# A change to a kernel

A Trainium2 kernel in raw Bass. Each change is traced through the code before it is run; then its result is given, and at the end why.

## The inputs

From the reference program:

~~~python
kernel_name = 'mk_hybrid_d1_jaxref_r8_c4e386'
~~~

The reference program's inputs, by name, type and shape:

~~~text
L0_attn_a_x: float32 [8, 512, 128]
L0_attn_a_W: float32 [400, 128]
L0_attn_b_Wq: float32 [128, 128]
L0_attn_b_Wk: float32 [128, 128]
L0_attn_b_Wv: float32 [128, 128]
L0_attn_b_Wgamma: float32 [128, 16]
L0_attn_b_Wf: float32 [128, 16]
L0_attn_b_Wg1: float32 [128, 8]
L0_attn_b_Wg2: float32 [8, 128]
L0_attn_b_Wo: float32 [128, 128]
L0_attn_b_norm_w: float32 [128]
L0_ffn_w_red: float32 [128, 16]
L0_ffn_wg: float32 [8, 16]
L0_ffn_w1: float32 [8, 128, 512]
L0_ffn_b1: float32 [8, 512]
L0_ffn_w2: float32 [8, 512, 128]
L0_ffn_b2: float32 [8, 128]
~~~

## The kernel

This version passes the check below. Parts that the changes do not touch are left out, as marked.

~~~python
from contextlib import ExitStack
import concourse.bass as bass
from concourse import mybir
F32 = mybir.dt.float32
BF16 = mybir.dt.bfloat16
I32 = mybir.dt.int32
ALU = mybir.AluOpType
ACT = mybir.ActivationFunctionType
AX = mybir.AxisListType
RMAX = bass.bass_isa.ReduceOp.max
P = 128
B, T, C = 8, 512, 128
H, HD = 16, 8
# ... lines 14 to 43 left out
CH = 8
NCH = T // CH
EPS_K = 1e-12
def attention(nc, x, xin, W, fs, keep, w_red, wg, b1, b2):
    with ExitStack() as ctx:
        def sb(name, shape, dt=F32):
            return ctx.enter_context(nc.sbuf_tensor("a_" + name, shape, dt))
# ... lines 51 to 56 left out
        wn = sb("wn", [P, 4, C])
# ... lines 58 to 134 left out
        TURN, QK, VALUES, SUMS, DECAY = 4, 6, 9, 15, 22
# ... lines 136 to 141 left out
        def _(sp):
# ... lines 143 to 145 left out
            def features(bb, k):
                for c, done in enumerate(("split_hi", "split_mid", "split_lo")):
                    sp.wait_ge(s[done], 2 * bb + 2)
                    for t, at in enumerate((Q_AT, K_AT)):
                        sp.dma_start(scratch[k, t, :, at[c], :],
                                     parts[:, t, c, :].unsqueeze(1).broadcast_to([P, len(range(NPARTS)[at[c]]), T]))\
# ... lines 152 to 187 left out
        def _(pool):
            st = 0
            def step(ins):
                nonlocal st
                st += 1
                ins.then_inc(s["c_step"], 1)
                pool.wait_ge(s["c_step"], st)
# ... lines 195 to 198 left out
            pool.wait_ge(s["c_step"], st)
# ... lines 200 to 206 left out
            pool.wait_ge(s["c_step"], st)
# ... lines 208 to 213 left out
            pool.wait_ge(s["c_step"], st)
# ... lines 215 to 225 left out
            pool.wait_ge(s["c_step"], st)
            pool.sem_inc(s["consts"], 1)
            def values_off(bb, k, j, first=False):
# ... lines 229 to 236 left out
                pool.tensor_tensor(
                    vo[:, vo_at(j, j + 1):vo_at(j, j + 1) + n, :, :],
                    vd[:, k, j, :, :].unsqueeze(1).broadcast_to([P, n, NP, 18]),
                    reach[:, :, j, j:NM - 1].rearrange("p a i -> p i a").unsqueeze(3)
                    .broadcast_to([P, n, NP, 18]), ALU.mult).then_inc(s["vo_done"], 1)
# ... lines 242 to 263 left out
            def add_half(b, k, hf):
                step = 5 * (2 * b + hf)
                pool.wait_ge(s["fin_step"], step + 3)
                pool.tensor_tensor(y[:, :, :, :], acc[:, :, :, 0:HD],
                                   rnorm[:, :, :].unsqueeze(3).broadcast_to([P, 16, 2, HD]), ALU.mult)\
# ... lines 269 to 354 left out
        def _(act):
            act.dma_start(wn[:, 0:3, :], W[0:3 * C, :].rearrange("(j p) c -> p j c", p=P)).then_inc(s["w_in"], 16)
            act.dma_start(wn[0:H, 3, :], W[3 * C:3 * C + H, :]).then_inc(s["w_in"], 16)
            act.wait_ge(s["w_in"], 32)
            act.activation(sq[:, :], wn[:, 0, :], ACT.Square, accum_out=wss[:, 0:1]).then_inc(s["guard_step"], 1)
            act.activation(dia_sb[:, 0, 0:C], wn[:, 1, :], ACT.Square, accum_out=wss[:, 1:2]).then_inc(s["guard_step"], 1)
# ... lines 361 to 364 left out
            def turned(bb):
                act.wait_ge(s["xnT_ps"], bb + 1)
                act.wait_ge(s["v_ps"], bb)
                act.activation(xnT[:, :], M0[:, :], ACT.Copy).then_inc(s["xnT_sb"], 1)
            def split_high(bb, t):
                act.wait_ge(s["qk_ps"], 2 * bb + t + 1)
                act.wait_ge(s["parts_out"], 96 * bb)
                act.activation(parts[:, t, 0, :], (M0, M1)[t][:, :], ACT.Copy).then_inc(s["split_hi"], 1)
            def split_mid(bb, t):
                act.wait_ge(s["split_rest"], 2 * bb + t + 1)
                act.activation(parts[:, t, 1, :], rest[:, t, :], ACT.Copy).then_inc(s["split_mid"], 1)
            def values(bb, k, q, first=False):
# ... lines 377 to 382 left out
                for par in range(2):
                    lo, hi = L * par, L * par + L
                    act.activation(
                        vd[lo:hi, k, 4 * q:4 * q + 4, :, 9 * par:9 * par + HD],
                        (M0, M1)[q][lo:hi, 0:288].rearrange("p (m c) -> p m c", c=72)[:, :, 0:64]
                        .rearrange("p m (a d) -> p m a d", d=HD), ACT.Copy).then_inc(s["v_sb"], 1)
# ... lines 389 to 417 left out
            def off_copy(b, hf):
# ... lines 419 to 421 left out
                act.activation(off_sb[:, hf, :], pOff[:, :], ACT.Copy).then_inc(s["off_done"], 1)
# ... lines 423 to 462 left out
            act.activation(here[:, 1:NM, :], here[:, 0:1, :].broadcast_to([KC, NM - 1, P]), ACT.Copy)\
                .then_inc(s["consts"], 1)
            act.activation(there[:, :, 1:NM, :], there[:, :, 0:1, :].broadcast_to([KC, NP, NM - 1, L]), ACT.Copy)\
# ... lines 466 to 483 left out
        def _(dve):
# ... lines 485 to 535 left out
            dve.tensor_scalar(wn[:, 0, :], wn[:, 0, :], guard[:, 1:2], None, ALU.mult).then_inc(s["w_scaled"], 1)
            def normalize(bb, first=False):
# ... lines 538 to 540 left out
                for i in range(TT):
                    j = TT * bb + i
                    dve.tensor_scalar(xn[:, i, :], x[:, bass.ds(j, 1), :].rearrange("p a c -> p (a c)"),
                                       mv[:, bass.ds(j, 1), 0:1].rearrange("p a c -> p (a c)"),
                                       rstd[:, 0, bass.ds(j, 1)], ALU.subtract, ALU.mult).then_inc(s["xn_done"], 1)
# ... lines 546 to 588 left out
            def reach_sums(bb):
# ... lines 590 to 594 left out
                dve.tensor_tensor(reach[:, :, :, :], b_cum[:, :, :].unsqueeze(2).broadcast_to([P, NP, NM, NM]),
                                  tail[:, :, :].unsqueeze(3).broadcast_to([P, NP, NM, NM]), ALU.add)\
# ... lines 597 to 617 left out
            def finish(b, k, hf, part):
# ... lines 619 to 627 left out
                if part == 0:
                    et = e_tok[:, k, :].rearrange("p (a x) -> p a x", x=4)[:, :, 2 * hf:2 * hf + 2].unsqueeze(3)\
                        .broadcast_to([P, 16, 2, 9])
# ... lines 631 to 635 left out
                if part == 3:
                    dve.tensor_tensor(y[:, :, :, :], acc[:, :, :, 0:HD],
                                      rnorm[:, :, :].unsqueeze(3).broadcast_to([P, 16, 2, HD]), ALU.mult)\
                        .then_inc(s["fin_step"], 1)
                if part == 4:
                    xs = x[:, bass.ds(TT * b, TT), :].rearrange("p i (a c) -> p (i a) c", c=32)[:, :, 16 * hf:16 * hf + 16]
# ... lines 642 to 716 left out
        def _(pe):
# ... lines 718 to 724 left out
            for j in range(3):
                pe.transpose(M0[:, P * j:P * j + P], wn[:, j, :], ident[:, :])
            pe.transpose(M0[:, 384:400], wn[0:H, 3, :], ident[0:H, 0:H]).then_inc(s["guard_step"], 1)
# ... lines 728 to 766 left out
            def decay_sums(bb, m):
# ... lines 768 to 780 left out
                pe.matmul(M[:, :].rearrange("p (a t) -> p a t", t=L), ident_b[:, :],
                          never[:, :].unsqueeze(1).broadcast_to([P, NP, L]), start=False, stop=True)\
                    .then_inc(s["decay_ps"], 1)
            def scores(b, k, n):
# ... lines 785 to 790 left out
                for Q in range(4):
                    p = 2 * Q + hf
                    at = L * (end - first) * (Q % 2)
                    for par in range(2):
                        lo, hi = L * par, L * par + L
                        ins = pe.matmul(pS[lo:hi, 2 * (n % 2) + Q // 2, at:at + L * (end - first)],
# ... lines 797 to 799 left out
            def attend(b, k, n):
# ... lines 801 to 813 left out
                for i in range(first, end):
                    for Q in range(4):
                        p = 2 * Q + hf
                        lo, hi = 32 * Q, 32 * Q + 18
                        wi = w[:, Q, L * (i - first):L * (i - first) + L]
# ... lines 819 to 889 left out
def experts(nc, x, xs_dram, ys_dram, s, keep, f, w_red, wg, w1, b1, w2, b2, out):
    with ExitStack() as ctx:
        def sb(name, shape, dt=F32):
            return ctx.enter_context(nc.sbuf_tensor(f"f{f}_" + name, shape, dt))
# ... lines 894 to 908 left out
        before = keep["before"]
# ... lines 910 to 970 left out
        def _(sp):
# ... lines 972 to 978 left out
            def ffn(f):
                sp.wait_ge(s["til_step"], 9 * f + 1)
                for e in range(E):
                    end = sp.value_load(fill[0:1, e:e + 1], min_val=0, max_val=(E - 1) * AREA + B * T)
                    sp.dma_start(xs_dram[f][bass.ds(end, ST), :].rearrange("(p a) c -> p (a c)", p=P),
# ... lines 984 to 987 left out
                def load(r, q):
                    j = SLOTS * r + q
                    g = NS * f + j
                    row = sp.value_load(rows[0:1, bass.ds(j, 1)], min_val=0, max_val=SPARE_ROW)
# ... lines 992 to 997 left out
                    sp.dma_start(xs[:, q, :, :], xs_dram[f][bass.ds(row, ST), :]
# ... lines 999 to 1001 left out
                    sp.dma_start(w1s[:, q, :], w1[bass.ds(e, 1), :, :].rearrange("e p f -> p (e f)"))\
# ... lines 1003 to 1005 left out
                    sp.dma_start(w2s[:, q, :, :], w2[bass.ds(e, 1), :, :].rearrange("e (k p) d -> p (e k) d", p=P))\
                        .then_inc(ws_in[q], 16)
                    sp.dma_start(bias[:, q, :], biasT[:, bass.ds(e, 1), :].rearrange("p e k -> p (e k)")).then_inc(ws_in[q], 16)
# ... lines 1009 to 1029 left out
        def _(pool):
            def ffn(f):
# ... lines 1032 to 1034 left out
                for i in range(NT):
# ... lines 1036 to 1038 left out
                    pool.indirect_dma_start(xs_dram[f][:, :], bass.IndirectOffsetOnAxis(ap=pos[:, i:i + 1], axis=0),
                                            xa[:, i, :], None).then_inc(s["scat_done"], 16)
                def give_back(r, q):
                    pool.wait_ge(s["o_sb"], NS * f + SLOTS * r + q + 1)
                    pool.sem_inc(s["give"], 1)
                    for a in range(NC2):
                        pool.indirect_dma_start(ys_dram[f][:, :], bass.IndirectOffsetOnAxis(ap=who[:, q, a:a + 1], axis=0),
# ... lines 1046 to 1053 left out
        def _(act):
# ... lines 1055 to 1057 left out
            def ffn(f):
                act.wait_ge(s["f_consts"], 1)
                act.activation(grid(oh, 0)[:, :, 0], area_at[:, :], ACT.Copy).then_inc(s["carry"], 1)
# ... lines 1061 to 1064 left out
                def turned(g):
# ... lines 1066 to 1069 left out
                    act.activation(rT[:, g % 2, :], (bA, bB)[g % 2][:, :], ACT.Copy).then_inc(s["rT_sb"], 1)
                def carry(g):
# ... lines 1072 to 1075 left out
                    act.activation(grid(oh, g + 1)[:, :, 0], grid(cinc, g)[:, :, tiles_of(g)], ACT.Copy).then_inc(s["carry"], 1)
# ... lines 1077 to 1087 left out
                def x_copy(r, q, late=True):
# ... lines 1089 to 1092 left out
                    act.activation(xsT[:, q % 2, :], bA[:, 0:ST], ACT.Copy).then_inc(s["x_sb"], 1)
# ... lines 1094 to 1116 left out
        def _(dve):
# ... lines 1118 to 1166 left out
            def choose(g):
# ... lines 1168 to 1170 left out
                tb = top[:, at].unsqueeze(2).broadcast_to([P, n, E])
# ... lines 1172 to 1177 left out
                dve.tensor_tensor(hit[:, at, :], hit[:, at, :], pref[:, :].unsqueeze(1).broadcast_to([P, n, E]),
# ... lines 1179 to 1184 left out
                dve.tensor_tensor(grid(oh, g)[:, :, 1:], pref[:, :].unsqueeze(2).broadcast_to([P, E, n]),
                                  first[:, at].unsqueeze(1).broadcast_to([P, E, n]), ALU.is_equal)\
# ... lines 1187 to 1205 left out
            def tiles():
# ... lines 1207 to 1216 left out
                step(dve.tensor_tensor(more[:, :, :], total.unsqueeze(2).broadcast_to([P, E, nk]), k_at[:, :, :],
# ... lines 1218 to 1221 left out
                step(dve.tensor_tensor(past[:, :, :], tile_at[:, :].unsqueeze(2).broadcast_to([P, NS, E]),
                                       ends[:, :].unsqueeze(1).broadcast_to([P, NS, E]), ALU.is_ge))
                step(dve.tensor_tensor(past_r[:, :, :], past[:, :, :],
                                       rest_e[:, :].unsqueeze(1).broadcast_to([P, NS, E]), ALU.mult))
# ... lines 1226 to 1401 left out
def delta_rule(nc, x, row_in, counted, Wq, Wk, Wv, Wgamma, Wf, Wg1, Wg2, Wo, norm_w):
    with ExitStack() as ctx:
        def sb(name, shape, dt=F32):
            return ctx.enter_context(nc.sbuf_tensor("d_" + name, shape, dt))
# ... lines 1406 to 1413 left out
        for n in """cc_step c_consts stat_done rstd_step rstd_ready cw_in cn_done
            p_ps p_sb kp_done kd_ps gp_ps fg_in v_in knorm_sq knorm_step
            fg_sig decay_step prod_done sums_done qk_red w_step kpp_sb chain fetched act_step po_mul sum_ps o_red o_last
            gate_sig wo_step ot_ps oy_ps ost_step o_rstd o_sqrt ost_done""".split():
            s[n] = sem("d_" + n)
        (k_in, k_in_0), (q_in, q_in_0), (cs_ps, cs_ps_0) = counted
        og_done = [sem(f"og_done{k}") for k in range(2)]
        cq_out, cf_out = ([sem(f"{n}{k}") for k in range(2)] for n in ("cq_out", "cf_out"))
        o_out = [(cq_out[k], 8 * B) for k in range(2)] + [(cf_out[k], 16 * B) for k in range(2)]
        ident = sb("ident", [P, P])
        ones = sb("ones", [P, P])
        stats = sb("stats", [P, NT, 6])
        mv = sb("mv", [P, NT, 2])
        rstd = sb("rstd", [P, 4, NT])
        wqkv = sb("wqkv", [P, 3, C])
        wfg = sb("wfg", [P, 2 * H + HD])
        wg2 = sb("wg2", [2 * H + HD, C])
        wo = sb("wo", [P, C])
        nw = sb("nw", [P, 1])
        wo_c = sb("wo_c", [P, C])
        og = sb("og", [P, 3, T])
        eps_ln = sb("eps_ln", [P, 1])
        gate = sb("gate", [P, B, T])
        Q = sb("Q", [P, HD, CH, NCH])
        K = sb("K", [P, HD, CH, NCH])
        W = sb("W", [P, HD, CH, NCH])
        V = sb("V", [P, HD, CH, NCH])
        fg = sb("fg", [P, 2, T])
        alpha = sb("alpha", [P, T])
        beta = sb("beta", [P, T])
        G = sb("G", [P, CH, CH + 1, NCH])
        LL = sb("LL", [P, CH, CH, NCH])
        QQ = sb("QQ", [P, CH, CH, NCH])
        pb_d = sb("pb_d", [P, CH * HD * NCH])
        pb_p = sb("pb_p", [P, CH * HD * NCH])
        cn = pb_d[:, 0:2 * T].rearrange("p (k i c) -> p k i c", k=2, c=C)
        act3 = (og, pb_d[:, 2 * T:5 * T].rearrange("p (i t) -> p i t", t=T))
        cT = (pb_p[:, 0:T], pb_p[:, T:2 * T])
        fgl = (pb_p[0:2 * H, 2 * T:3 * T], pb_p[0:2 * H, 3 * T:4 * T])
        O = LL[:, :, :, :].rearrange("p j i c -> p (j i c)").rearrange("p (d t) -> p d t", t=T)
        og_flat = og[:, :, :].rearrange("p i t -> p (i t)")
        n_pu = HD * CH * (HD + 1)
        pu = og_flat[:, 0:2 * n_pu].rearrange("p (a v j k) -> p a v j k", a=2, v=HD, j=CH)
        ahead = og_flat[:, 2 * n_pu:2 * n_pu + 4 * CH * HD].rearrange("p (a i x) -> p a i x", a=2, i=2)
        g_flat = G[:, :, :, :].rearrange("p j i c -> p (j i c)")
        ob_a = g_flat[:, n_pu:n_pu + B * T // 2].rearrange("p (b t) -> p b t", b=B)
        ob_b = g_flat[:, n_pu + B * T // 2:n_pu + 3 * B * T // 4].rearrange("p (b t) -> p b t", b=B)
# ... lines 1461 to 1466 stand in the diff
        omv = sb("omv", [P, NT, 2])
        ors = sb("ors", [P, 2, NT])
        c0 = psum("c0", [P, T])
        c1 = psum("c1", [P, T])
        c2 = psum("c2", [P, T])
        c3 = psum("c3", [P, T])
        c4 = psum("c4", [P, T])
        c5 = psum("c5", [P, T])
        c6 = psum("c6", [P, T])
        c7 = psum("c7", [P, T])
        S = [t[:, 0:HD * HD].rearrange("p (v k) -> p v k", k=HD) for t in (c0, c1)]
        X = [t[:, 0:HD * CH].rearrange("p (v j) -> p v j", j=CH) for t in (c2, c3)]
        block = ctx.enter_context(nc.Block())
        def item(kind, b):
            at = 5 * b + 1 + ("q", "T", "k", "v", "f").index(kind)
            if kind == "T":
                return at - 5 if b else 0
            return at - 1 if b == B - 1 and kind != "q" else at
        def bank(kind, b):
            return (c0, c1, c2)[item(kind, b) % 3]
        N_ITEMS = item("f", B - 1) + 1
        pick = LL[:, :, :, :].rearrange("p j i c -> p (j i c)")[:, 0:2 * P - H]
        kd_in = [G[:, :, :, :].rearrange("p j i c -> p (j i c)")[:, 2304 * k:2304 * k + 2304] for k in range(2)]
        kd_sum = ((c3[:, :], 0), (c4[:, :], 512), (c6[:, :], 1024), (c7[:, 0:256], 1536), (c5[:, :], 1792))
        rn_of = W[:, :, :, :].rearrange("p d j c -> p (d j c)")
        N_KK = 5
        QK = [(j, lo, min(4, j + 1 - lo)) for j in range(CH) for lo in range(0, j + 1, 4)]
        banks = (c0, c1, c2, c3, c4, c5, c6, c7)
        def slot(k):
            return (c0, c1, c2, c5, c6, c7)[k // 2][:, 256 * (k % 2):256 * (k % 2) + 256]
        def qk_total(k, n):
            return slot(k)[:, 0:NCH * n].rearrange("p (i c) -> p i c", c=NCH)
        KW = [(i, lo, min(4, CH - lo)) for i in range(CH - 1) for lo in range(i, CH, 4)]
        PIECES = [("qk",) + p for p in QK] + [("kw",) + p for p in KW]
        KW_AT = len(QK)
        def held(g, n):
            return (pb_d, pb_p)[g // 2 % 2][:, 2048 * (g % 2):2048 * (g % 2) + 512 * n]
        def kw_total(i):
            return banks[3 + i % 2]
        UNITS = [(0, 0), (1, 0), (0, 1), (1, 1), (2, 0), (2, 1), (3, 0), (3, 1)]
# ... lines 1507 to 1515 left out
        def _(sp):
# ... lines 1517 to 1530 left out
            def relayout():
                for b in range(B):
# ... lines 1533 to 1540 left out
                    if b == 5:
                        to_heads(0, Q, 0, 4, q_in)
# ... lines 1543 to 1549 left out
                to_heads(0, Q, 4, 8, q_in)
                to_heads(2, V, 0, 4, s["v_in"])
                to_heads(2, V, 4, 8, s["v_in"])
            def back():
                o_rows = o_dram.rearrange("b (h d) t -> (b h) d t", d=HD)
                for k, (lo, hi, groups) in enumerate(((0, T // 2, 8), (T // 2, 3 * T // 4, 12), (3 * T // 4, T, 16))):
                    sp.wait_ge(s["o_red"], groups)
                    if k == 2:
                        sp.wait_ge(s["o_last"], 2)
                    sp.dma_start(o_rows[:, :, lo:hi], O[:, :, lo:hi]).then_inc(o_out[k][0], 16)
                    sp.wait_ge(o_out[k][0], o_out[k][1] + 16)
                    if k == 0:
                        for q in range(4):
                            sp.dma_start(ob_a[:, 2 * q:2 * q + 2, :],
                                         o_dram[2 * q:2 * q + 2, :, lo:hi].rearrange("b p t -> p b t"))\
                                .then_inc(row_in[q], 16)
                    else:
                        for h in range(2):
                            sp.dma_start((ob_b, ob_c)[k - 1][:, 4 * h:4 * h + 4, :],
                                         o_dram[4 * h:4 * h + 4, :, lo:hi].rearrange("b p t -> p b t"))\
                                .then_inc(row_in[2 * k + 2 + h], 16)
            relayout()
            back()
        @block.gpsimd
        def _(pool):
            st = 0
            def step(ins):
                nonlocal st
                st += 1
                ins.then_inc(s["cc_step"], 1)
                pool.wait_ge(s["cc_step"], st)
            step(pool.memset(ident[:, :], 0.0))
            step(pool.memset(ones[:, :], 1.0 / C))
            step(pool.memset(eps_ln[:, :], EPS_LN))
            step(pool.memset(pick[:, :], 0.0))
            step(pool.memset(pick[:, P - H:P], 1.0))
            step(pool.affine_select(out=pick[:, P - H:P], in_=pick[:, P - H:P], compare_op=ALU.is_ge, fill=0.0,
                                    base=0, pattern=[[-HD, H]], channel_multiplier=1))
            step(pool.affine_select(out=pick[:, P - H:P], in_=pick[:, P - H:P], compare_op=ALU.is_ge, fill=0.0,
                                    base=HD - 1, pattern=[[HD, H]], channel_multiplier=-1))
            step(pool.memset(QQ[:, :, :, :].rearrange("p j i c -> p (j i c)"), 0.0))
            pool.affine_select(out=ident[:, :], in_=ident[:, :], compare_op=ALU.not_equal, fill=1.0,
                               base=0, pattern=[[-1, P]], channel_multiplier=1).then_inc(s["c_consts"], 1)
# ... lines 1593 to 1604 stand in the diff
                pool.tensor_tensor(po[:, 8:16],
                                   QQ[:, :, :, bass.ds(c, 1)].rearrange("p j i c -> p i (j c)").unsqueeze(3)
# ... lines 1607 to 1612 stand in the diff
                for a in range(8):
                    outputs(r, a)
            for a in range(8):
# ... lines 1616 to 1622 stand in the diff
                        .then_inc(og_done[0], 1)
        @block.scalar
        def _(act):
            act.wait_ge(s["rstd_step"], 1)
            act.activation(rstd[:, 2, :], rstd[:, 1, :], ACT.Sqrt).then_inc(s["rstd_step"], 1)
            def turned(b):
                act.wait_ge(s["p_ps"], item("T", b) + 1)
                act.activation(cT[b % 2].rearrange("p (j c) -> p j c", j=CH),
                               bank("T", b)[:, :].rearrange("p (c j) -> p j c", j=CH), ACT.Copy).then_inc(s["p_sb"], 1)
            def silu(i, b):
                kind = "qkv"[i]
                act.wait_ge(s["p_ps"], item(kind, b) + 1)
                act.activation(act3[b % 2][:, i, :], bank(kind, b)[:, :], ACT.Silu).then_inc(s["p_sb"], 1)
            turned(0)
            for b in range(B):
                if b >= 2:
                    act.wait_ge(cf_out[b % 2], 32 * (b // 2))
                    act.wait_ge(cq_out[b % 2], 16 * (b // 2))
                    act.wait_ge(s["kp_done"], b - 1)
                silu(0, b)
                if b + 1 < B:
                    turned(b + 1)
                silu(1, b)
                silu(2, b)
                act.wait_ge(s["p_ps"], item("f", b) + 1)
                act.activation(gate[2 * H:2 * H + HD, b, :].rearrange("p (c j) -> p c j", j=CH),
                               bank("f", b)[2 * H:2 * H + HD, :].rearrange("p (j c) -> p c j", j=CH), ACT.Copy)
                act.activation(fgl[b % 2], bank("f", b)[0:2 * H, :], ACT.Copy).then_inc(s["p_sb"], 1)
            act.wait_ge(s["kd_ps"], B)
            act.activation(rn_of[:, T:2 * T], c5[:, :], ACT.Sqrt).then_inc(s["knorm_sq"], 1)
# ... lines 1653 to 1658 stand in the diff
                    .then_inc(s["kpp_sb"], 1)
            act.wait_ge(s["kpp_sb"], CH - 1)
            def keep_out(r, a, chunks=4):
                g = 2 * r + a
                act.wait_ge(s["sum_ps"], g + 1)
                act.activation(O[:, :, bass.ds(4 * CH * g, CH * chunks)],
                               (c5, c6)[a][:, 0:64 * chunks].rearrange("p (t v) -> p v t", v=HD), ACT.Copy)\
                    .then_inc(s["o_red"], 1)
            def fetch(c, at):
                act.activation(g_ahead[:, at:at + 1], G[:, CH - 1, 0, bass.ds(c, 1)], ACT.Copy)
                act.activation(ahead[:, at, 0].rearrange("p (k j) -> p k j", k=HD),
                               K[:, :, :, bass.ds(c, 1)].rearrange("p k j c -> p k (j c)"), ACT.Copy)
                act.activation(pu[:, at, :, :, HD], V[:, :, :, bass.ds(c, 1)].rearrange("p v j c -> p v (j c)"), ACT.Copy)
                act.activation(ahead[:, at, 1].rearrange("p (j k) -> p j k", j=CH),
                               W[:, :, :, bass.ds(c, 1)].rearrange("p d j c -> p j (d c)"), ACT.Copy)\
                    .then_inc(s["fetched"], 1)
            def serve(r, a, last=False):
                c = 8 * r + a
                early = isinstance(r, int) and 8 * r + a < 2
                act.wait_ge(s["chain"], 4 * c + 2)
                act.activation(ps[:, :, :, CH], S[a % 2], ACT.Copy, scale=g_ahead[:, a % 2:a % 2 + 1])\
                    .then_inc(s["act_step"], 1)
                if not early:
                    act.wait_ge(s["po_mul"], 2 * c - 3)
                act.activation(s_sb[:, a % 2].rearrange("p k v -> p v k"), S[a % 2], ACT.Copy)\
                    .then_inc(s["act_step"], 1)
                if not (last and a == 7):
                    act.wait_ge(s["act_step"], 3 * c + 1)
                    fetch(c + 1, (a + 1) % 2)
                act.wait_ge(s["chain"], 4 * c + 4)
                if not early:
                    act.wait_ge(s["po_mul"], 2 * c - 2)
                act.activation(x_sb[:, a % 2].rearrange("p j v -> p v j"), X[a % 2], ACT.Copy)\
                    .then_inc(s["act_step"], 1)
            def gate_of(b):
                act.wait_ge(s["gp_ps"], b + 1)
                act.activation(gate[:, b, :], (c4, c7)[b % 2][:, :], ACT.Sigmoid).then_inc(s["gate_sig"], 1)
            def round_of(r, first=False, last=False):
                for a in range(8):
# ... lines 1698 to 1715 left out
        def _(dve):
# ... lines 1717 to 1741 left out
            def key_products(b):
                k = act3[b % 2][:, 1, :].rearrange("p (j c) -> p j c", j=CH)
                to = kd_in[b % 2]
                def square(lo, j, i, n):
                    dve.tensor_tensor(to[:, lo:lo + NCH * n * n].rearrange("p (j i c) -> p j i c", j=n, i=n),
                                      k[:, j:j + n, :].unsqueeze(2).broadcast_to([P, n, n, NCH]),
                                      k[:, i:i + n, :].unsqueeze(1).broadcast_to([P, n, n, NCH]), ALU.mult)
# ... lines 1749 to 1767 left out
            def product(g):
# ... lines 1769 to 1771 left out
                if kind == "kw":
                    dve.tensor_tensor(held(g, n).rearrange("p (i d c) -> p i d c", d=HD, c=NCH),
                                      LL[:, j, lo:lo + n, :].unsqueeze(2).broadcast_to([P, n, HD, NCH]),
                                      K[:, :, lo:lo + n, :].rearrange("p d i c -> p i d c"), ALU.mult)\
                        .then_inc(s["prod_done"], 1)
                else:
                    dve.tensor_tensor(held(g, n).rearrange("p (d i c) -> p d i c", d=HD, c=NCH),
                                      K[:, :, lo:lo + n, :], Q[:, :, j:j + 1, :].broadcast_to([P, HD, n, NCH]), ALU.mult)\
                        .then_inc(s["prod_done"], 1)
            dn = 0
            def dstep(ins):
                nonlocal dn
                dn += 1
                ins.then_inc(s["decay_step"], 1)
                dve.wait_ge(s["decay_step"], dn)
            f, gm, rn = fg[:, 0, :], fg[:, 1, :], rn_of[:, T:2 * T]
            fj = f.rearrange("p (j c) -> p j c", j=CH)
            aj = alpha[:, :].rearrange("p (j c) -> p j c", j=CH)
# ... lines 1790 to 1797 left out
            dstep(dve.scalar_tensor_tensor(alpha[:, :], f, -1.0, f, ALU.mult, ALU.mult))
            dstep(dve.tensor_tensor(alpha[:, :], alpha[:, :], gm, ALU.mult))
            dstep(dve.tensor_copy(G[:, 0, 0, :], fj[:, 0, :]))
            dve.wait_ge(s["knorm_step"], 2)
            dstep(dve.tensor_copy(G[:, :, :, :].rearrange("p j i c -> p (j i) c")[:, 1:CH * CH + CH:CH + 2, :],
                                  rn.rearrange("p (j c) -> p j c", j=CH)))
            dstep(dve.tensor_tensor(alpha[:, :], alpha[:, :], rn, ALU.mult))
            for j in range(1, CH):
                dstep(dve.tensor_tensor(G[:, j, 0:j + 1, :], G[:, j - 1, 0:j + 1, :],
                                        fj[:, j:j + 1, :].broadcast_to([P, j + 1, NCH]), ALU.mult))
            dstep(dve.tensor_copy(bj[:, 0, :], aj[:, 0, :]))
            dstep(dve.tensor_tensor(bj[:, 1:CH, :], aj[:, 1:CH, :], G[:, 0:CH - 1, 0, :], ALU.mult))
            for j in range(1, CH):
                dve.tensor_tensor(LL[:, j, 0:j, :], G[:, j - 1, 1:j + 1, :], aj[:, j:j + 1, :].broadcast_to([P, j, NCH]),
                                  ALU.mult).then_inc(s["decay_step"], 1)
# ... lines 1813 to 1815 left out
            dve.wait_ge(s["decay_step"], dn)
            def key_sums(at, j, i, n):
                dve.tensor_tensor(LL[:, j:j + n[0], i:i + n[1], :],
                                  at.rearrange("p (j i c) -> p j i c", j=n[0], i=n[1]),
                                  LL[:, j:j + n[0], i:i + n[1], :], ALU.mult).then_inc(s["qk_red"], 1)
            key_sums(c3[:, :], 4, 0, (2, 4))
            key_sums(c4[:, :], 6, 0, (2, 4))
            key_sums(c6[:, 0:256], 2, 0, (2, 2))
            key_sums(c6[:, 256:512], 6, 4, (2, 2))
            pairs = LL[:, :, :, :].rearrange("p j i c -> p (j i) c")[:, CH:CH * CH:2 * CH + 2, :]
            dve.tensor_tensor(pairs, c7[:, 0:256].rearrange("p (j c) -> p j c", c=NCH), pairs, ALU.mult)\
                .then_inc(s["qk_red"], 1)
            dve.wait_ge(s["p_ps"], N_ITEMS)
            dve.wait_ge(k_in, k_in_0 + 48)
            dve.wait_ge(q_in, q_in_0 + 32)
            for g in range(4):
                product(g)
            dve.wait_ge(s["knorm_step"], 2)
            dve.tensor_tensor(W[:, :, :, :].rearrange("p d j c -> p d (j c)"), K[:, :, :, :].rearrange("p d j c -> p d (j c)"),
                              beta[:, :].unsqueeze(1).broadcast_to([P, HD, T]), ALU.mult).then_inc(s["w_step"], 1)
            wn = 1
            dve.wait_ge(s["qk_red"], N_KK)
            dve.wait_ge(s["w_step"], wn)
            for i in range(1, CH - 1):
                m = CH - 1 - i
                t = og[:, 0:2, :].rearrange("p a t -> p (a t)")[:, 0:NCH * m * i]\
                    .rearrange("p (j l c) -> p j l c", l=i, c=NCH)
                dve.wait_ge(s["w_step"], wn)
                dve.tensor_tensor(t, LL[:, i + 1:CH, i:i + 1, :].broadcast_to([P, m, i, NCH]),
                                  LL[:, i:i + 1, 0:i, :].broadcast_to([P, m, i, NCH]), ALU.mult).then_inc(s["w_step"], 1)
                dve.wait_ge(s["w_step"], wn + 1)
                dve.tensor_tensor(LL[:, i + 1:CH, 0:i, :], LL[:, i + 1:CH, 0:i, :], t, ALU.add).then_inc(s["w_step"], 1)
                wn += 2
                product(3 + i)
            product(10)
            product(11)
            dve.wait_ge(s["w_step"], wn)
            for i in range(CH - 1):
                dve.tensor_tensor(LL[:, i, i + 1:CH, :], LL[:, i + 1:CH, i, :], G[:, CH - 1, i + 2:CH + 1, :], ALU.mult)\
                    .then_inc(s["w_step"], 1)
            dve.tensor_copy(LL[:, :, :, :].rearrange("p j i c -> p (j i) c")[:, 0:CH * CH:CH + 1, :],
                            G[:, CH - 1, 1:CH + 1, :]).then_inc(s["w_step"], 1)
            wn += CH
# ... lines 1859 to 1869 stand in the diff
                dve.wait_ge(s["sums_done"], (k | 1) + 1)
                dve.tensor_tensor(QQ[:, j, lo:lo + n, :], qk_total(k, n), G[:, j, lo + 1:lo + n + 1, :], ALU.mult)\
                    .then_inc(s["qk_red"], 1)
            dve.wait_ge(s["qk_red"], N_KK + len(QK))
            for i in range(1, CH):
                m = CH - i
                t = og[:, 0:2, :].rearrange("p a t -> p (a t)")[:, 0:NCH * m * i]\
                    .rearrange("p (j l c) -> p j l c", l=i, c=NCH)
                if KW_AT + 4 + i < len(PIECES):
                    product(KW_AT + 4 + i)
                dve.wait_ge(s["w_step"], wn)
                dve.tensor_tensor(t, QQ[:, i:CH, i:i + 1, :].broadcast_to([P, m, i, NCH]),
                                  LL[:, i:i + 1, 0:i, :].broadcast_to([P, m, i, NCH]), ALU.mult).then_inc(s["w_step"], 1)
                dve.wait_ge(s["w_step"], wn + 1)
                dve.tensor_tensor(QQ[:, i:CH, 0:i, :], QQ[:, i:CH, 0:i, :], t, ALU.add).then_inc(s["w_step"], 1)
                wn += 2
            dve.wait_ge(s["prod_done"], len(PIECES))
            dve.tensor_tensor(K[:, :, CH - 1, :], K[:, :, CH - 1, :],
                              G[:, CH - 1, CH:CH + 1, :].broadcast_to([P, HD, NCH]), ALU.mult).then_inc(s["w_step"], 1)
            wn += 1
            dve.wait_ge(s["w_step"], wn)
            dve.wait_ge(s["v_in"], 32)
            dve.wait_ge(s["kpp_sb"], CH - 1)
            def chain(r, a):
                c = 4 * r + a
                n = 4 * c
                at = a % 2
                k_c = ahead[:, at, 0].rearrange("p (k j) -> p k j", k=HD)
                w_c = ahead[:, at, 1].rearrange("p (j k) -> p j k", j=CH)
                dve.wait_ge(s["fetched"], c + 1)
                dve.wait_ge(s["chain"], n + 1)
                dve.tensor_tensor(pu[:, at, :, :, 0:HD], w_c.unsqueeze(1).broadcast_to([P, HD, CH, HD]),
                                  S[at].unsqueeze(2).broadcast_to([P, HD, CH, HD]), ALU.mult)\
                    .then_inc(s["chain"], 1)
                if not (isinstance(r, int) and 4 * r + a < 2):
                    dve.wait_ge(s["act_step"], 3 * c - 3)
                dve.wait_ge(s["chain"], n + 2)
                dve.tensor_reduce(X[at], pu[:, at], AX.X, ALU.add).then_inc(s["chain"], 1)
                dve.wait_ge(s["chain"], n + 3)
                dve.tensor_tensor(ps[:, :, :, 0:CH], k_c.unsqueeze(1).broadcast_to([P, HD, HD, CH]),
                                  X[at].unsqueeze(2).broadcast_to([P, HD, HD, CH]), ALU.mult).then_inc(s["chain"], 1)
                dve.wait_ge(s["act_step"], 3 * c + 1)
                dve.wait_ge(s["chain"], n + 4)
                dve.tensor_reduce(S[1 - at], ps[:, :, :, :], AX.X, ALU.add).then_inc(s["chain"], 1)
            dve.memset(c0[:, 0:HD * HD], 0.0).then_inc(s["w_step"], 1)
            dve.wait_ge(s["w_step"], wn + 1)
            dve.sem_inc(s["chain"], 1)
            for a in range(4):
                chain(0, a)
            with dve.Fori(1, NCH // 4) as r:
                for a in range(4):
                    chain(r, a)
            def last_sum(a):
                c = NCH - 4 + a
                dve.wait_ge(s["po_mul"], 2 * c + 2)
                dve.tensor_reduce(O[:, :, CH * c:CH * c + CH].rearrange("p v j -> p j v"),
                                  products_of(NCH // 4 - 1, a).rearrange("p k j v -> p j v k"), AX.X, ALU.add)\
                    .then_inc(s["o_last"], 1)
            def gated(t, k, h, at):
                b4 = slice(4 * h, 4 * h + 4)
                dve.wait_ge(row_in[2 * k + 2 + h], 32)
                dve.tensor_tensor(t[:, b4, :], t[:, b4, :], gate[:, b4, at:at + P], ALU.mult).then_inc(og_done[1], 1)
            def moments(u):
                tp = turned_in[u % 3]
                dve.wait_ge(s["ot_ps"], u + 1)
                for k in range(4):
                    ins = dve.bn_stats(ost[:, 4 * u + k, :], tp[:, P * k:P * k + P])
                ins.then_inc(s["stat_done"], 1)
                dve.wait_ge(s["stat_done"], 2 * NT + u + 1)
                for k in range(4):
                    ins = dve.bn_aggr(omv[:, 4 * u + k, :], ost[:, 4 * u + k, :])
                ins.then_inc(s["ost_step"], 1)
            def add_in(u):
                i, h = UNITS[u]
                yp = mapped_in[u % 3]
                at = slice(4 * u, 4 * u + 4)
                dve.wait_ge(s["o_sqrt"], u + 1)
                dve.reciprocal(ors[:, 1, at], ors[:, 0, at]).then_inc(s["o_rstd"], 1)
                dve.wait_ge(s["oy_ps"], u + 1)
                dve.wait_ge(s["o_rstd"], u + 1)
                for k in range(4):
                    j = TT * (4 * h + k) + i
# ... lines 1952 to 1958 stand in the diff
            for h in range(2):
                gated(ob_b, 1, h, T // 2)
            for u in range(1, len(UNITS)):
                if u == 6:
                    for h in range(2):
                        gated(ob_c, 2, h, 3 * T // 4)
                moments(u)
                add_in(u - 1)
            add_in(len(UNITS) - 1)
        @block.tensor
        def _(pe):
            pe.wait_ge(s["c_consts"], 1)
            pe.wait_ge(s["cw_in"], 144)
            def room(kind, b):
                n = item(kind, b)
                if n >= 3:
                    pe.wait_ge(s["p_sb"], n - 2)
            def turn(b):
                room("T", b)
                pe.wait_ge(s["cn_done"], TT * b + TT)
                for i in range(TT):
                    ins = pe.transpose(bank("T", b)[:, P * i:P * i + P], cn[:, b % 2, i, :], ident[:, :])
                ins.then_inc(s["p_ps"], 1)
            def project(kind, b, rows, w):
                room(kind, b)
                pe.wait_ge(s["p_sb"], item("T", b) + 1)
                pe.matmul(bank(kind, b)[0:rows, :], w, cT[b % 2], start=True, stop=True).then_inc(s["p_ps"], 1)
            def key_sums(b):
                pe.wait_ge(s["kp_done"], b + 1)
                for to, lo in kd_sum:
                    ins = pe.matmul(to, pick[:, P - H - H * b:2 * P - H - H * b], kd_in[b % 2][:, lo:lo + to.shape[1]],
                                    start=(b == 0), stop=(b == B - 1))
                ins.then_inc(s["kd_ps"], 1)
            turn(0)
            for b in range(B):
                project("q", b, P, wqkv[:, 0, :])
                if b + 1 < B:
                    turn(b + 1)
                project("k", b, P, wqkv[:, 1, :])
                project("v", b, P, wqkv[:, 2, :])
# ... lines 1999 to 2003 left out
            def sums(g):
                kind, j, lo, n = PIECES[g]
                pe.wait_ge(s["prod_done"], g + 1)
# ... lines 2007 to 2018 left out
            pe.wait_ge(s["wo_step"], 1)
            pe.matmul(c7[:, 2 * C:3 * C], ones[:, :], wo[:, :], start=True, stop=True).then_inc(cs_ps, 1)
            for g in range(len(PIECES)):
                if g == 6:
                    pe.wait_ge(s["qk_red"], N_KK)
                    pe.wait_ge(s["knorm_sq"], 1)
                if g == 10:
                    pe.wait_ge(s["wo_step"], 2)
                sums(g)
            pe.wait_ge(s["qk_red"], N_KK + len(QK))
            pe.wait_ge(s["kpp_sb"], CH - 1)
            def add_up(r, a, chunks=4):
                g = 2 * r + a
                pe.wait_ge(s["po_mul"], 8 * g + 2 * chunks)
                if not (isinstance(r, int) and r == 0):
                    pe.wait_ge(s["o_red"], g - 1)
                po = (pb_p, pb_d)[a][:, 0:1024 * chunks].rearrange("p (c k x) -> p k c x", k=16, x=64)
                for k in range(16):
                    ins = pe.matmul((c5, c6)[a][:, 0:64 * chunks].rearrange("p (c x) -> p c x", x=64), ident[:, :],
                                    po[:, k], start=(k == 0), stop=(k == 15))
                ins.then_inc(s["sum_ps"], 1)
            def map_unit(u):
                i, h = UNITS[u]
                tp, yp = turned_in[u % 3], mapped_in[u % 3]
                if i < 2:
                    pe.wait_ge(og_done[0], 2 * h + 2)
                else:
                    pe.wait_ge(og_done[1], 2 * (i - 2) + h + 1)
                if u == 1:
                    pe.wait_ge(s["chain"], 4 * NCH + 1)
                    pe.wait_ge(s["act_step"], 3 * NCH)
                if u >= 3:
                    pe.wait_ge(s["ost_step"], u - 2)
                for k in range(4):
                    ins = pe.transpose(tp[:, P * k:P * k + P], o_tile(i, 4 * h + k), ident[:, :])
                ins.then_inc(s["ot_ps"], 1)
                if u >= 3:
                    pe.wait_ge(s["ost_done"], u - 2)
                for k in range(4):
                    ins = pe.matmul(yp[:, P * k:P * k + P], o_tile(i, 4 * h + k), wo_c[:, :], start=True, stop=True)
# ... lines 2059 to 2065 stand in the diff
                gate_of(b)
            add_up(0, 0)
            for b in range(6, B):
                gate_of(b)
            add_up(0, 1)
            with pe.Fori(1, NCH // 8 - 1) as r:
                for a in range(2):
                    add_up(r, a)
            add_up(NCH // 8 - 1, 0)
            map_unit(0)
            add_up(NCH // 8 - 1, 1, chunks=2)
            for u in range(1, len(UNITS)):
                map_unit(u)
def build(nc, xin, W, Wq, Wk, Wv, Wgamma, Wf, Wg1, Wg2, Wo, norm_w, w_red, wg, w1, b1, w2, b2, out):
    with ExitStack() as ctx:
        def sb(name, shape, dt=F32):
            return ctx.enter_context(nc.sbuf_tensor(name, shape, dt))
        def sem(name):
            return ctx.enter_context(nc.semaphore(name))
        xs_dram = [nc.dram_tensor(f"xs_dram{i}", [E * AREA, C + 1], F32, kind="Internal").ap() for i in range(2)]
        ys_dram = [nc.dram_tensor(f"ys_dram{i}", [B * T + SLOTS * ST, C], F32, kind="Internal").ap() for i in range(2)]
        x = sb("x", [P, NT, C])
        s = {}
        for n in """f_consts fc_step stat_done root_done rstd_step xnf_done
            rT_ps rT_sb carry rank_step id_done who_done give lg_ps lg_step lg_exp rank_ps pos_step pos_done til_step fill_done rows_done
            zero_done scat_done x_ps x_sb h_ps h_sb y_ps y_sb o_ps o_sb add_done
            x_out fw_in wg_step wgT_ps wgT_sb""".split():
            s[n] = sem("f_" + n)
        for n, m in (("xs_in", SLOTS), ("ws_in", SLOTS), ("ys_out", SLOTS), ("row_in", B)):
            s[n] = [sem(f"f_{n}{k}") for k in range(m)]
        keep = {
            "ident": sb("ident", [P, P]),
            "before": sb("before", [P, P]),
            "ones": sb("ones", [P, P]),
            "blank": sb("blank", [P, NC2, C + 1]),
            "w_gate": sb("w_gate", [P, E]),
            "pref": sb("pref", [P, E]),
            "restart_e": sb("restart_e", [P, 2, E * (1 + GT)]),
            "tile_at": sb("tile_at", [P, NS]),
            "area_at": sb("area_at", [P, E]),
# ... lines 2106 to 2137 left out
~~~

## The check

Each version is built for the chip and then run in the instruction-level simulator with its race detector on. The run must end, and the outputs must be finite and agree with the reference within bounds. A version can fail by a data race, a semaphore race, a deadlock, NaN or inf, wrong values, a read of memory that it has not written, or a refusal by the build. The simulator fills memory that was never written with NaN and refuses most reads of bytes that still belong to an earlier tile.

## Change 1, to the kernel above

~~~diff
--- before.py
+++ after.py
@@ -1461,6 +1461,7 @@
         ob_c = fg[:, :, :].rearrange("p i t -> p (i t)").rearrange("p (b t) -> p b t", b=B)
         ps = G[:, :, :, :].rearrange("p j i c -> p (j i c)")[:, 0:n_pu].rearrange("p (v k j) -> p v k j", v=HD, k=HD)
         g_ahead = sb("g_ahead", [P, 2])
+        qd = sb("qd", [P, 2, HD, CH])
         s_sb = sb("s_sb", [P, 2, HD, HD])
         x_sb = sb("x_sb", [P, 2, CH, HD])
         ost = sb("ost", [P, NT, 6])
@@ -1593,12 +1594,16 @@
             def outputs(r, a):
                 c = 8 * r + a
                 po = products_of(a // 4, a % 4)
+                pool.tensor_tensor(qd[:, a % 2], Q[:, :, :, bass.ds(c, 1)].rearrange("p k j c -> p k (j c)"),
+                                   alpha[:, :].rearrange("p (j c) -> p j c", j=CH)[:, :, bass.ds(c, 1)]
+                                   .rearrange("p j c -> p (j c)").unsqueeze(1).broadcast_to([P, HD, CH]), ALU.mult)\
+                    .then_inc(s["cc_step"], 1)
+                pool.wait_ge(s["cc_step"], st + 1 + c)
                 pool.wait_ge(s["act_step"], 3 * c + 2)
                 if a % 4 == 0 and not (isinstance(r, int) and r == 0):
                     pool.wait_ge(s["sum_ps"], 2 * r + a // 4 - 1)
                 pool.tensor_tensor(po[:, 0:8],
-                                   Q[:, :, :, bass.ds(c, 1)].rearrange("p k j c -> p k (j c)").unsqueeze(3)
-                                   .broadcast_to([P, HD, CH, HD]),
+                                   qd[:, a % 2].unsqueeze(3).broadcast_to([P, HD, CH, HD]),
                                    s_sb[:, a % 2].unsqueeze(2).broadcast_to([P, HD, CH, HD]), ALU.mult)\
                     .then_inc(s["po_mul"], 1)
                 pool.wait_ge(s["act_step"], 3 * c + 3)
@@ -1607,6 +1612,7 @@
                                    .broadcast_to([P, CH, CH, HD]),
                                    x_sb[:, a % 2].unsqueeze(2).broadcast_to([P, CH, CH, HD]), ALU.mult)\
                     .then_inc(s["po_mul"], 1)
+            pool.wait_ge(s["gate_sig"], 1)
             for a in range(8):
                 outputs(0, a)
             with pool.Fori(1, NCH // 8 - 1) as r:
@@ -1616,7 +1622,7 @@
                 outputs(NCH // 8 - 1, a)
                 if a < 4:
                     if a == 0:
-                        pool.wait_ge(s["gate_sig"], B)
+                        pool.wait_ge(s["gate_sig"], B + 1)
                     pool.wait_ge(row_in[a], 32)
                     two = slice(2 * a, 2 * a + 2)
                     pool.tensor_tensor(ob_a[:, two, :], ob_a[:, two, :], gate[:, two, 0:T // 2], ALU.mult)\
@@ -1653,6 +1659,9 @@
             act.wait_ge(s["fg_in"], 32)
             act.activation(fg[:, :, :].rearrange("p a t -> p (a t)"), fg[:, :, :].rearrange("p a t -> p (a t)"),
                            ACT.Sigmoid).then_inc(s["fg_sig"], 1)
+            act.wait_ge(s["decay_step"], 7 + 2 * (CH - 1))
+            act.activation(alpha[:, :].rearrange("p (j c) -> p j c", j=CH), G[:, :, 0, :], ACT.Copy)\
+                .then_inc(s["gate_sig"], 1)
             for i in range(CH - 1):
                 act.wait_ge(s["sums_done"], KW_AT + max(k for k, p in enumerate(KW) if p[0] == i) + 1)
                 act.activation(K[:, :, i, :], kw_total(i)[:, :].rearrange("p (d c) -> p d c", d=HD), ACT.Copy)\
@@ -1859,11 +1868,6 @@
             dve.wait_ge(s["w_step"], wn)
             for g in range(KW_AT, KW_AT + 3):
                 product(g)
-            dve.wait_ge(s["prod_done"], KW_AT)
-            dve.tensor_tensor(Q[:, :, :, :], Q[:, :, :, :],
-                              G[:, :, 0, :].unsqueeze(1).broadcast_to([P, HD, CH, NCH]), ALU.mult)\
-                .then_inc(s["w_step"], 1)
-            wn += 1
             product(KW_AT + 3)
             product(KW_AT + 4)
             for k, (j, lo, n) in enumerate(QK):
@@ -1952,7 +1956,7 @@
                     ins = dve.scalar_tensor_tensor(x[:, j, :], yp[:, P * k:P * k + P], ors[:, 1, 4 * u + k:4 * u + k + 1],
                                                    x[:, j, :], ALU.mult, ALU.add)
                 ins.then_inc(s["ost_done"], 1)
-            dve.wait_ge(s["gate_sig"], B)
+            dve.wait_ge(s["gate_sig"], B + 1)
             last_sum(2)
             moments(0)
             last_sum(3)
@@ -2059,7 +2063,7 @@
                 ins.then_inc(s["oy_ps"], 1)
             def gate_of(b):
                 if b >= 2:
-                    pe.wait_ge(s["gate_sig"], b - 1)
+                    pe.wait_ge(s["gate_sig"], b)
                 pe.matmul((c4, c7)[b % 2][:, :], wg2[2 * H:2 * H + HD, :], gate[2 * H:2 * H + HD, b, :],
                           start=True, stop=True).then_inc(s["gp_ps"], 1)
             for b in range(6):
~~~

### Trace

1. The hunks, in order.
- Hunk 1 adds SBUF tensor `qd`, [P, 2, 8, 8] fp32, 512 bytes per partition.
- Hunk 2 adds a Pool product `qd[:, a % 2] = Q * alpha` per chunk, with an increment and a wait on `cc_step`. `po[:, 0:8]` now reads `qd` in place of `Q`.
- Hunk 3 adds a Pool wait `gate_sig >= 1` before the first `outputs`.
- Hunk 4 moves Pool's wait from `gate_sig >= B` to `B + 1`.
- Hunk 5 adds an ACT wait `decay_step >= 21`, a copy of `G[:, :, 0, :]` into `alpha`, and an increment of `gate_sig`.
- Hunk 6 removes the DVE in-place scaling of `Q`, its `prod_done >= KW_AT` wait and one `w_step` increment with `wn += 1`.
- Hunk 7 moves DVE's `gate_sig` wait to `B + 1`.
- Hunk 8 moves PE's `gate_of` wait from `b - 1` to `b`.

2. Counts on `cc_step`. The printed Pool code has eight `step(...)` calls, so `st = 8`; the last `affine_select` increments `c_consts` instead. Chunk 0 raises the count to 9 and waits for 9. Chunk 20 (r = 2, a = 4) waits for 29, and chunk 63 for 72. All 64 chunks run, through r = 0, the `Fori` over 1..6, and r = 7. Only Pool increments it in the printed lines. The wait orders the `qd` write before its read.

3. Reuse of a `qd` slot. Chunk c + 2 writes the slot that chunk c's first product reads. Is that read finished? Chunk c's read increments `po_mul` to 2c + 1. Before chunk c + 2's write, Pool has waited `cc_step >= st + 2 + c` on chunk c + 1's `qd` write, a later Pool instruction than that read. The Trainium skill, GPSIMD Engine Reference, gives completion as all eight cores done, with per-core strict FIFO given on the TensorE page, and each core works on its own 16 partitions. Completion of chunk c + 1's write therefore follows each core's share of chunk c's read. The waits `act_step >= 3(c+1)+2` add less: ACT waits only `po_mul >= 2(c+1) - 3 = 2c - 1`. The `cc_step` wait is the line that closes the reuse.

4. The count 21 on `decay_step`. The formula is 7 + 7 + 7. The printed `dstep` calls are: two on `alpha`, the copy to `G[:, 0, 0, :]`, the diagonal copy, `alpha *= rn` (5), the loop j = 1..7 (12), two `bj` steps (14), then seven plain increments for the `LL` rows (21). The total equals the constant, which suggests no further `dstep` earlier. Lines 1790 to 1797 are left out, so an earlier step there cannot be checked. With the printed count, 21 is reached only by the last `LL[:, 7, 0:7, :]` product, the final printed reader of `aj`. Only DVE increments the semaphore, so the value has one meaning.

5. Overwriting `alpha`. The readers are the `bj` steps (13, 14) and the `LL` rows (15 to 21), all complete at 21. Later printed DVE code uses `beta`, `LL`, `K`, `Q` and `G`, not `alpha`. ACT's write follows all these reads.

6. ACT's read of `G[:, :, 0, :]`. Row 0 is written at step 3 and rows 1 to 7 at steps 6 to 12, inside 21. Earlier use of `G` as `kd_in` ended before those writes. Who next writes these bytes? `ps` is the first 576 elements of `G`, which covers `G[:, 0, 0, :]`. ACT writes `ps[..., CH]` in `serve`, after `act.wait_ge(s["kpp_sb"], CH - 1)` on its own later copies. DVE writes `ps` in `chain`, after `dve.wait_ge(s["kpp_sb"], CH - 1)`. The Trainium skill, PSUM — Partial Sum Buffer, states the ScalarE queue is strict FIFO, and the `kpp_sb` increments sit on copies issued after the new one. `ob_a` and `ob_b` loads into `G` follow `o_red`, later still. These waits close the overwrite.

7. Can the new ACT wait hang? DVE needs `knorm_step >= 2` before step 4. ACT's `knorm_sq` Sqrt and `fg_sig` Sigmoid stand before the new wait. One or two lines near 1653 to 1655 and DVE's lines 1790 to 1797 are not printed; no printed `knorm_step` increment comes after the new wait on ACT. ACT's next work waits `sums_done`, which needs DVE products issued after step 21 anyway, so no cycle appears.

8. `gate_sig` after the change. All increments come from ACT: the copy gives 1, and the sigmoid of batch b gives b + 2. PE's batch b reuses the bank of b − 2, whose sigmoid gives b: batch 2 waits 2, batch 7 waits 7, as written. The final value is B + 1 = 9, the value Pool and DVE now wait for. Pool's `gate_sig >= 1` is met by the copy alone, since ACT's `gate_of` is defined after `kpp_sb`. The calls in lines 1698 to 1715 are left out. No two engines compete for a value.

9. Pool's new read of `Q`, now ahead of `act_step`. `Q` is written by the `to_heads` DMAs on `q_in`. Chunk 0's read follows only `gate_sig >= 1`, hence `decay_step >= 21`. DVE's `dve.wait_ge(q_in, q_in_0 + 32)` comes after step 21 and after the DVE `key_sums` calls. So the chain Pool ← ACT ← DVE does not include that wait. In the old code Pool read `Q` after `act_step >= 2`, which followed `chain` and thereby the `q_in` wait.

10. Does another path order the `Q` loads before step 21? ACT waits `fg_in >= 32` before the copy. On SP, `to_heads(0, Q, 0, 4, q_in)` is issued at b = 5, and `to_heads(0, Q, 4, 8, q_in)` after the loop and lines 1543 to 1549, followed in `relayout` only by the `V` loads. Whatever `fg` loads lie in the left-out lines are issued before the second `Q` load or come from elsewhere. The Trainium skill, DMA: Bandwidth & Descriptors, says completion is not FIFO per issuing engine and only the full semaphore count shows landed data. The printed waits on `q_in` are DVE's alone, and `k_in` and `v_in` are also awaited only later. Chunk 0's read spans all 128 partitions, including those of batches 4 to 7. Nothing printed orders that DMA write against Pool's read. Chunk 1 onward follows `act_step >= 3` and is safe.

11. Removed block. The `prod_done >= KW_AT` wait guarded the in-place write of `Q`, which is gone. Later, `prod_done >= len(PIECES)` still guards the `K` write. `wn` and `w_step` both drop by one and stay matched. The `held` reuse waits in `product` are left out.

12. Legality and values. Both new Pool operands are SBUF fp32, with shapes [P, 8, 8]. ACT's copy is [P, 8, 64] on both sides. `qd[k, j] = Q[k, j, c] * G[j, 0, c]` equals the removed scaling.

13. Weighing. Counts, bank reuse and values hold. The fault is chunk 0's `qd` product reading `Q` with no path from `q_in`. It is an unordered pair whatever the timing; a late load would show as stale or unwritten data, but the race is met first. The forecast is a data race between the `Q` DMA and Pool's first read.

Verdict before the run: it fails with a data race (chance of passing: 17 in 100).

### Result

The version failed with a data race.

~~~text
RaceCondition: Single-core race (core 0)
READ(d_Q) without proper synchronization with prior op WRITE(d_Q) that updates f_zero_done to 64, but this READ only waited on f_zero_done >= 48. The prior op is SDMA packets on HWDGE queue of SP (qSPDynamicHW) engines 0,1,2,3,4,5,6,7,8,9,10,11,12,13,14,15 (#273 on engine 0).
Prior Instruction I-10358 :  SP DMACopy wait:S[cq_out1]>=64 out=[dt.float32@d_Q_set+262144:[[4096, 64], [1, 4096]]] in=[dt.float32@head_dram_set+262144:[[4096, 64], [1, 4096]]] queue=qSPDynamicHW mode=Copy oob_is_err=True cce_op=AluOpType.bypass single_packet=False ant_dge_precooked=False  update:S[f_zero_done]+=16
Current Instruction I-10405 :  PL TensorTensor wait:S[d_gate_sig]>=1 out=[dt.float32@d_qd_set:[[128, 128], [1, 64]]] in=[dt.float32@d_Q_set:[[4096, 128], [64, 64]], dt.float32@d_alpha_set:[[512, 128], [0, 8], [64, 8]]] op=AluOpType.mult  update:S[d_cc_step]++1
~~~

## Trying a fix

Steps 9 and 10 found this. The message's `f_zero_done` is `q_in`: the second `Q` load raises it to 64, `q_in_0 + 32`, while Pool's first `qd` product, behind `d_gate_sig` >= 1, is ordered only after 48. Pool needs the full count before that product.

~~~diff
--- before.py
+++ after.py
@@ -1614,4 +1614,5 @@
                     .then_inc(s["po_mul"], 1)
             pool.wait_ge(s["gate_sig"], 1)
+            pool.wait_ge(q_in, q_in_0 + 32)
             for a in range(8):
                 outputs(0, a)
~~~

Pool now waits for the same full count as DVE before its first read of `Q`, and the queue order carries this to all later chunks. The printed `Q` loads do not depend on `outputs`, so no cycle appears. A later increment of the shared semaphore is likely ordered after DVE's existing wait on the counted loads. The remaining risk is a hidden second fault, such as the reuse of `qd` or a count in left-out lines; the traced counts make that unlikely. Chance of passing: 90 in 100.

The patched version passed the check.

The run confirms that a Pool wait for both `Q` loads closes the race and that the other counts hold in the simulator; the patched version was not run on a chip. That `f_zero_done` is `q_in`, with `q_in_0` = 32, was read from the message, since the binding is in no printed line. The patch cures the fault and keeps the whole change. It gives up only the overlap of chunk 0's `qd` product with those loads.

## Why change 1 failed

The rule is the one that step 10 takes from the Trainium skill, DMA: Bandwidth & Descriptors: only the full semaphore count shows that the data has landed. Before the change, Pool's first read of `Q` stood behind `act_step`, and through `chain` behind DVE's wait for both loads.

A chip is exposed too: if the load lands late, chunk 0's `qd` is built from stale bytes for batches 4 to 7. How often that happens was not run.

The trace in hindsight. Steps 9 and 10 decided it, and both hold.

Step 10 rested on left-out SP lines. The message confirms that the second load is unordered, and adds that the first load was likely covered already, by a path that is not printed.

Step 7 is wrong that ACT lines near 1653 to 1655 are not printed: the diff shows lines 1653 to 1658 in full, and none of them increments `knorm_step`. Of the two places that it names, only DVE's lines 1790 to 1797 were out of its sight, so its conclusion is unchanged.

Steps 4, 7, 8 and 11 also leaned on left-out lines. The patched version keeps the `decay_step` count of 21, the `gate_sig` counts, the removal of the scaling block and step 3's `qd` reuse unchanged, so the simulator accepts them. The trace named no second fault, and the run showed none.

To carry over. When a read of a DMA-loaded buffer moves to another engine or ahead of an existing wait, follow the first trip's waits back and confirm that one of them comes after the load's full semaphore count. Later trips may inherit an order that the first trip lacks.
